# A change to a kernel

A Trainium2 kernel in Tile for eight cores. Each change is traced through the code before it is run; then its result is given, and at the end why.

## The inputs

From the reference program:

~~~python
kernel_name = 'mk_adaln_d2_jaxref_r4_6d753e'
~~~

The reference program's inputs, by name, type and shape, before any split over the cores:

~~~text
L0_attn_X: bfloat16 [2, 2048, 256]
L0_attn_W_q: bfloat16 [256, 256]
L0_attn_W_k: bfloat16 [256, 256]
L0_attn_W_v: bfloat16 [256, 256]
L0_attn_W_o: bfloat16 [256, 256]
L0_ffn_gate_w: bfloat16 [8, 256]
L0_ffn_expert_w: bfloat16 [8, 256, 256]
L0_c: bfloat16 [2, 256]
L0_wmod: bfloat16 [256, 1536]
L1_attn_key: bfloat16 [512, 4, 256]
L1_attn_value: bfloat16 [512, 4, 256]
L1_attn_u_w: bfloat16 [512, 256]
L1_attn_u_b: bfloat16 [512]
L1_attn_v_w: bfloat16 [512, 256]
L1_attn_v_b: bfloat16 [512]
L1_attn_o_w: bfloat16 [256, 512]
L1_attn_o_b: bfloat16 [256]
L1_attn_pos: bfloat16 [8, 511]
L1_attn_zero: bfloat16 [8, 1]
L1_attn_neg: bfloat16 [8, 511]
L1_ffn_ln_w: bfloat16 [256]
L1_ffn_Wg: bfloat16 [256, 8]
L1_ffn_bg: bfloat16 [8]
L1_ffn_W1a: bfloat16 [8, 256, 1024]
L1_ffn_b1a: bfloat16 [8, 1024]
L1_ffn_W1b: bfloat16 [8, 256, 1024]
L1_ffn_b1b: bfloat16 [8, 1024]
L1_ffn_W2: bfloat16 [8, 1024, 256]
L1_ffn_b2: bfloat16 [8, 256]
L1_c: bfloat16 [2, 256]
L1_wmod: bfloat16 [256, 1536]
~~~

## The kernel

This version passes the check below.

~~~python
import contextlib
import numpy as np
import ml_dtypes
import concourse.bass as bass
import concourse.tile as tile
from concourse import mybir
from concourse.kernels.custom_comms.mesh import tile_mesh_allgather_device, tile_mesh_alltoall_device
F32 = mybir.dt.float32
BF = mybir.dt.bfloat16
AF = mybir.ActivationFunctionType
OP = mybir.AluOpType
AX = mybir.AxisListType
RG = [list(range(8))]
NPBF = ml_dtypes.bfloat16
def input_shard_spec():
    hg = ("core_b", "hbm")
    return {
        "L0_attn_W_q": (hg, None),
        "L0_attn_W_k": (hg, None),
        "L0_attn_W_v": (hg, None),
    }
def _consts():
    perm = np.zeros((64, 3 * 128 + 64), np.float32)
    for h in range(4):
        for d in range(16):
            src = 16 * h + d
            rot_src = 16 * h + (d ^ 1)
            sgn = -1.0 if d % 2 == 0 else 1.0
            perm[src, 32 * h + d] = 1.0
            perm[rot_src, 32 * h + 16 + d] = sgn
            for r in range(2):
                perm[src, 128 + 32 * h + 16 * r + d] = 1.0
                perm[rot_src, 256 + 32 * h + 16 * r + d] = sgn
    perm[:, 384:] = np.eye(64)
    theta = 10000.0 ** (-2.0 * np.arange(8, dtype=np.float32) / 16)
    ang = np.arange(2048, dtype=np.float32)[None, :] * theta[:, None].astype(np.float32)
    cos, sin = np.cos(ang), np.sin(ang)
    tq = np.zeros((128, 2048), np.float32)
    tck = np.zeros((128, 2048), np.float32)
    tsk = np.zeros((128, 2048), np.float32)
    for h in range(4):
        for d in range(16):
            tq[32 * h + d] = cos[d // 2]
            tq[32 * h + 16 + d] = sin[d // 2]
            for r in range(2):
                tck[32 * h + 16 * r + d] = cos[d // 2]
                tsk[32 * h + 16 * r + d] = sin[d // 2]
    rope = np.stack([tq, tck, tsk], 1)
    ident = np.eye(128, dtype=np.float32)
    tri = (np.arange(128)[None, :] >= np.arange(128)[:, None]).astype(np.float32)
    tri4 = np.concatenate([tri, tri], 1)
    ones = np.ones((128, 128), np.float32)
    zz = np.zeros((128, 128), np.float32)
    c128 = np.concatenate([ident, tri4, ones, zz, ident, zz], 1)
    sel = np.zeros((8, 8 * 128 + 512), np.float32)
    for e in range(8):
        sel[e, e * 128 : (e + 1) * 128] = 1.0
        sel[e, 1024 + e * 64 : 1024 + (e + 1) * 64] = 1.0
    neg = -1e30 * (np.arange(128)[None, :] > np.arange(128)[:, None]).astype(np.float32)
    hsel = np.repeat(np.eye(4, dtype=np.float32), 32, 0)
    gd = np.concatenate([neg, neg.T, hsel], 1)
    rev = np.tile(8.0 - np.arange(8, dtype=np.float32), (128, 4))
    return perm, rope, c128, sel, rev, gd
def kernel(tc, ins, outs):
    nc = tc.nc
    V, S, G, T = nc.vector, nc.scalar, nc.gpsimd, nc.tensor
    out = outs[0]
    perm_np, rope_np, c128_np, sel_np, rev_np, gd_np = _consts()
    perm_d = nc.inline_tensor(perm_np.astype(NPBF), name="perm_c")
    rope_d = nc.inline_tensor(rope_np.astype(NPBF), name="rope_c")
    c128_d = nc.inline_tensor(c128_np.astype(NPBF), name="c128_c")
    sel_d = nc.inline_tensor(sel_np.astype(NPBF), name="sel_c")
    gd_d = nc.inline_tensor(gd_np.astype(NPBF), name="gd_c")
    rev_d = nc.inline_tensor(rev_np[:, :16].copy(), name="rev_c")
    pid_d = nc.inline_tensor((np.arange(8) // 4).astype(np.float32).reshape(8, 1), name="pid_c")
    pid = nc.sync.partition_id()
    with contextlib.ExitStack() as es:
        cp = es.enter_context(tc.sbuf_pool(name="cp", bufs=1))
        ps = es.enter_context(tc.psum_pool(name="ps", bufs=4))
        po = es.enter_context(tc.psum_pool(name="po", bufs=3))
        wk = es.enter_context(tc.sbuf_pool(name="wkb", bufs=1))
        ea = contextlib.ExitStack()
        ap = ea.enter_context(tc.sbuf_pool(name="ap", bufs=1))
        wa_ = ea.enter_context(tc.sbuf_pool(name="wka", bufs=2))
        def big(shape, dt=F32):
            return ps.tile(shape, dt, tag="S", name="psS")
        def gen(shape, dt=F32):
            return po.tile(shape, dt, tag="g", name="psG")
        def ld(eng, shape, src, name, dt=BF, pool=None):
            t = (pool or cp).tile(shape, dt, name=name)
            eng.dma_start(t[:], src)
            return t
        def bc(ap2, shape):
            return ap2.rearrange("p (a o) -> p a o", o=1).broadcast_to(shape)
        X = ins["L0_attn_X"]
        xb = X[bass.ds(pid // 4, 1)].rearrange("b (t p) d -> p (b t) d", p=128)
        def slot(tag, n=6144):
            return cp.tile([128, n], BF, tag=tag, name=tag)
        bh = slot("slot_bh", 8192)
        batch_x = bh[:, 0:4096].rearrange("p (a b) -> p a b", a=16)
        hT = bh[:, 4096:8192].rearrange("p (a b) -> p a b", a=2)
        rope = slot("slot_rope")[:, :].rearrange("p (a b) -> p a b", a=3)
        wmall = slot("slot_wm")
        wts = slot("slot_wts")
        wmv = [ins[f"L{l}_wmod"].rearrange("(k p) f -> p k f", p=128) for l in range(2)]
        cT = [ap.tile([128, 2, 2], BF, name=f"cT{l}") for l in range(2)]
        wm = [wmall[:, 3072 * l : 3072 * l + 3072].rearrange("p (a b) -> p a b", a=2) for l in range(2)]
        nc.sync.dma_start(batch_x[:, 0:4, :], xb[:, 0:4, :])
        for l in range(2):
            for b in range(2):
                nc.scalar.dma_start(cT[l][:, :, b : b + 1], ins[f"L{l}_c"][b].rearrange("(k p o) -> p k o", p=128, o=1))
        nc.gpsimd.dma_start(wm[0][:, :, 0:512], wmv[0][:, :, 0:512])
        c128 = ld(nc.sync, [128, 896], c128_d[:, :], "c128")
        wq = ld(nc.gpsimd, [64, 256], ins["L0_attn_W_q"][:, :], "wq", pool=ap)
        wkk = ld(nc.gpsimd, [64, 256], ins["L0_attn_W_k"][:, :], "wkk", pool=ap)
        wv = ld(nc.gpsimd, [64, 256], ins["L0_attn_W_v"][:, :], "wv", pool=ap)
        perm = ld(nc.sync, [64, 448], perm_d[:, :], "perm", pool=ap)
        gd = ld(nc.gpsimd, [128, 260], gd_d[:, :], "gd", pool=ap)
        pidp = ap.tile([128, 1], F32, name="pidp")
        nc.sync.dma_start(pidp[:], pid_d[bass.ds(pid, 1), :].to_broadcast([128, 1]))
        nc.sync.dma_start(rope[:, :, 0:512], rope_d[:, :, 0:512])
        for q in range(1, 4):
            nc.sync.dma_start(batch_x[:, 4 * q : 4 * q + 4, :], xb[:, 4 * q : 4 * q + 4, :])
            nc.sync.dma_start(rope[:, :, q * 512 : (q + 1) * 512], rope_d[:, :, q * 512 : (q + 1) * 512])
        nc.sync.dma_start(wm[0][:, :, 512:1536], wmv[0][:, :, 512:1536])
        nc.sync.dma_start(wm[1], wmv[1])
        xo = cp.tile([128, 2, 2, 256], BF, name="xo")
        xr = X.rearrange("b (j r p) d -> r p j b d", j=2, r=8)
        for j in range(2):
            nc.sync.dma_start(xo[:, j], xr[bass.ds(pid, 1)][0, :, j])
        sel = ld(nc.sync, [8, 1536], sel_d[:, :], "sel")
        wo = ld(nc.sync, [128, 2, 256], ins["L0_attn_W_o"].rearrange("(k p) d -> p k d", p=128), "wo", pool=ap)
        gw = ld(nc.sync, [8, 256], ins["L0_ffn_gate_w"][:, :], "gw", pool=ap)
        ew = wts[:, 0:4096].rearrange("p (e k h) -> p e k h", e=8, k=2)
        nc.sync.dma_start(ew, ins["L0_ffn_expert_w"].rearrange("e (k p) h -> p e k h", p=128))
        rev = ld(nc.sync, [128, 2, 8], rev_d[:, :].rearrange("p (a b) -> p a b", a=2), "rev", F32)
        uw = wts[:, 4096:5120].rearrange("p (k h) -> p k h", k=4)
        nc.sync.dma_start(uw, ins["L1_attn_u_w"].rearrange("(k p) h -> p k h", p=128))
        vw = wts[:, 5120:6144].rearrange("p (k h) -> p k h", k=4)
        nc.sync.dma_start(vw, ins["L1_attn_v_w"].rearrange("(k p) h -> p k h", p=128))
        ow = ld(nc.sync, [128, 2, 512], ins["L1_attn_o_w"].rearrange("(k p) h -> p k h", p=128), "ow", pool=ap)
        rows = ap.tile([16, 128], BF, name="rows")
        nc.sync.dma_start(rows[0:4], ins["L1_attn_u_b"].rearrange("(m p) -> m p", p=128))
        nc.sync.dma_start(rows[4:8], ins["L1_attn_v_b"].rearrange("(m p) -> m p", p=128))
        nc.sync.dma_start(rows[8:10], ins["L1_ffn_ln_w"].rearrange("(m p) -> m p", p=128))
        zpn = ap.tile([8, 3], BF, name="zpn")
        nc.sync.dma_start(zpn[:, 0:1], ins["L1_attn_zero"][:, :])
        nc.sync.dma_start(zpn[:, 1:2], ins["L1_attn_pos"][:, 0:1])
        nc.sync.dma_start(zpn[:, 2:3], ins["L1_attn_neg"][:, 0:1])
        ob = ld(nc.sync, [1, 256], ins["L1_attn_o_b"].rearrange("(o f) -> o f", o=1), "ob")
        bg = ld(nc.sync, [1, 8], ins["L1_ffn_bg"].rearrange("(o f) -> o f", o=1), "bg")
        wg = ld(nc.sync, [128, 2, 8], ins["L1_ffn_Wg"].rearrange("(k p) e -> p k e", p=128), "wg")
        b1 = ap.tile([128, 128], BF, name="b1")
        nc.sync.dma_start(b1[0:64], ins["L1_ffn_b1a"].rearrange("e (m p) -> (e m) p", p=128))
        nc.sync.dma_start(b1[64:128], ins["L1_ffn_b1b"].rearrange("e (m p) -> (e m) p", p=128))
        b2 = ld(nc.sync, [8, 256], ins["L1_ffn_b2"][:, :], "b2")
        w1a, w1b, w2 = [], [], []
        def load_expert(e, t):
            w1a.append(t[:, 0:2048].rearrange("p (k f) -> p k f", k=2))
            w1b.append(t[:, 2048:4096].rearrange("p (k f) -> p k f", k=2))
            w2.append(t[:, 4096:6144].rearrange("p (k f) -> p k f", k=8))
            nc.sync.dma_start(w1a[e], ins["L1_ffn_W1a"][e].rearrange("(k p) f -> p k f", p=128))
            nc.sync.dma_start(w1b[e], ins["L1_ffn_W1b"][e].rearrange("(k p) f -> p k f", p=128))
            nc.sync.dma_start(w2[e], ins["L1_ffn_W2"][e].rearrange("(k p) f -> p k f", p=128))
        ident = c128[:, 0:128]
        tri2 = c128[:, 128:384].rearrange("p (a b) -> p a b", a=2)
        ones = c128[:, 384:512]
        def idpad(k):
            return c128[:, 640 - 128 * k : 896 - 128 * k]
        half = cp.tile([128, 4], F32, name="half")
        V.memset(half[:], 0.5)
        econ = cp.tile([128, 2], F32, name="econ")
        V.memset(econ[:], float(np.e))
        mhalf = cp.tile([128, 4], F32, name="mhalf")
        V.memset(mhalf[:], -0.5)
        order = es.enter_context(contextlib.ExitStack())
        order.enter_context(tc.manual_schedule(engines={mybir.EngineType.DVE}))
        def ln_apply(dst, src, n, wkp, nm):
            for _ in ln_steps(dst, src, n, wkp, nm):
                pass
        def ln_steps(dst, src, n, wkp, nm):
            st = wkp.tile([128, n, 6], F32, name=f"st{nm}")
            mv = wkp.tile([128, n, 2], F32, name=f"mv{nm}")
            rs = wkp.tile([128, n], F32, name=f"rs{nm}")
            for i in range(n):
                V.bn_stats(st[:, i, :], src[:, i, :])
                V.bn_aggr(mv[:, i, :], st[:, i, :])
            V.tensor_scalar(rs[:], mv[:, :, 1], 1e-5, None, OP.add)
            G.tensor_tensor(rs[:], rs[:], mhalf[:, 0:n], OP.pow)
            yield 0
            for i in range(n):
                V.tensor_scalar(dst[:, i, :], src[:, i, :], mv[:, i, 0:1], rs[:, i : i + 1], OP.subtract, OP.mult)
        xns, lns = {}, {}
        def ln_stats(q):
            xns[q] = wa_.tile([128, 4, 256], BF, name="xn", bufs=2)
            lns[q] = ln_steps(xns[q], batch_x[:, 4 * q : 4 * q + 4, :], 4, wa_, "a")
            next(lns[q])
        def ln_finish(q):
            for _ in lns[q]:
                pass
        ln_stats(0)
        sil = []
        for l in range(2):
            th = ap.tile([128, 2, 2], F32, name=f"th{l}")
            S.activation(th[:], cT[l][:], AF.Tanh, scale=0.5)
            sf = ap.tile([128, 2, 2], F32, name=f"sf{l}")
            cf = ap.tile([128, 2, 2], F32, name=f"cf{l}")
            V.tensor_scalar(cf[:], cT[l][:], 0.5, None, OP.mult)
            V.scalar_tensor_tensor(sf[:], th[:], 1.0, cf[:], OP.add, OP.mult)
            sh = ap.tile([128, 2, 2], BF, name=f"sh{l}")
            V.tensor_copy(sh[:], sf[:])
            sl = ap.tile([128, 2, 2], BF, name=f"sl{l}")
            V.tensor_sub(sl[:], sf[:], sh[:])
            sil.append((sh, sl))
        modT = [cp.tile([128, 12, 2], F32, name=f"modT{l}") for l in range(2)]
        def mods(l, c0, c1):
            pm = gen([128, 12, 2])
            for ch in range(c0, c1):
                n = 0
                for k in range(2):
                    for part in sil[l]:
                        T.matmul(pm[:, ch, :], lhsT=wm[l][:, k, ch * 128 : (ch + 1) * 128], rhs=part[:, k, :],
                                 start=(n == 0), stop=(n == 3))
                        n += 1
            V.tensor_copy(modT[l][:, c0:c1, :], pm[:, c0:c1, :])
            for ch in (2, 8):
                if c0 <= ch < c1:
                    V.tensor_scalar(modT[l][:, ch : ch + 2, :], modT[l][:, ch : ch + 2, :], 1.0, None, OP.add)
            for ch in (4, 10):
                if c0 <= ch < c1:
                    g = modT[l][:, ch : ch + 2, :]
                    sgn = ap.tile([128, 2, 2], F32, name=f"sgn{l}{ch}")
                    mag = ap.tile([128, 2, 2], F32, name=f"mag{l}{ch}")
                    V.tensor_scalar(sgn[:], g, 0.0, 2.0, OP.is_ge, OP.mult)
                    V.tensor_scalar(mag[:], g, -1.0, 0.25, OP.mult, OP.max)
                    V.tensor_tensor(mag[:], mag[:], g, OP.max)
                    V.scalar_tensor_tensor(g, sgn[:], 1.0, mag[:], OP.subtract, OP.mult)
        mods(0, 0, 4)
        dm = ap.tile([128, 4], F32, name="dm")
        ma = ap.tile([128, 4], F32, name="ma")
        V.tensor_sub(dm[:], modT[0][:, 0:4, 1], modT[0][:, 0:4, 0])
        V.scalar_tensor_tensor(ma[:], dm[:], pidp[:, 0:1], modT[0][:, 0:4, 0], OP.mult, OP.add)
        wqT = ap.tile([128, 2, 448], BF, name="wqT")
        for k in range(2):
            pw = gen([128, 448])
            T.matmul(pw[:, 0:128], lhsT=wq[:, k * 128 : (k + 1) * 128], rhs=perm[:, 0:128], start=True, stop=True)
            T.matmul(pw[:, 128:384], lhsT=wkk[:, k * 128 : (k + 1) * 128], rhs=perm[:, 128:384], start=True, stop=True)
            T.matmul(pw[:, 384:448], lhsT=wv[:, k * 128 : (k + 1) * 128], rhs=perm[:, 384:448], start=True, stop=True)
            S.copy(wqT[:, k, :], pw[:])
        ln_finish(0)
        ln_stats(1)
        qT = ap.tile([128, 2048], BF, name="qT")
        kTm = ap.tile([128, 4, 2048], BF, name="kTm")
        fb = ap.tile([128, 8, 64], BF, name="fb")
        nm = ap.tile([128, 2, 16, 4], F32, name="nm")
        for lo in (512, 1024, 1536):
            G.memset(kTm[:, :, lo : lo + 512], 0.0)
        va = ap.tile([128, 16, 4, 17], BF, name="va")
        G.memset(va[:, :, :, 16:17], 1.0)
        for lo, hi in ((0, 512),):
            for h in range(4):
                S.copy(kTm[:, h, lo:hi].rearrange("p (a b) -> p a b", b=128), c128[:, 512:640].rearrange("p (o f) -> p o f", o=1).broadcast_to([128, (hi - lo) // 128, 128]))
        snd = [cp.tile([128, 8, 64], BF, name=f"snd{j}") for j in range(2)]
        rcv = [cp.tile([128, 8, 64], BF, name=f"rcv{j}") for j in range(2)]
        pnorm = {}
        def stage_a(q):
            sl = slice(q * 512, (q + 1) * 512)
            xn = xns[q]
            pts = []
            for k in range(2):
                pt = gen([128, 512], BF)
                for i in range(4):
                    T.transpose(pt[:, i * 128 : (i + 1) * 128], xn[:, i, k * 128 : (k + 1) * 128], ident)
                pts.append(pt)
            for k in range(2):
                if q == 0:
                    S.activation(hT[:, k, sl], pts[k][:], AF.Identity, bias=ma[:, k : k + 1], scale=ma[:, 2 + k : 3 + k])
                else:
                    V.tensor_scalar(hT[:, k, sl], pts[k][:], ma[:, 2 + k : 3 + k], ma[:, k : k + 1], OP.mult, OP.add)
            yield 1.8
            k1 = wa_.tile([128, 512], F32, name="k1", bufs=1)
            k2 = wa_.tile([128, 512], F32, name="k2", bufs=1)
            for r, dst in ((1, k1), (2, k2), (0, None)):
                pq = gen([128, 512])
                for k in range(2):
                    T.matmul(pq[:], lhsT=wqT[:, k, 128 * r : 128 * r + 128], rhs=hT[:, k, sl], start=(k == 0), stop=(k == 1))
                V.tensor_mul(dst[:] if dst is not None else qT[:, sl], pq[:], rope[:, r, sl])
                if r == 2:
                    kc = wa_.tile([128, 512], BF, name="kc", bufs=2)
                    V.tensor_add(kc[:], k1[:], k2[:])
                yield 0.6
            pv = gen([128, 4, 64])
            for i in range(4):
                t = 4 * q + i
                for k in range(2):
                    T.matmul(pv[:, i, :], lhsT=hT[:, k, t * 128 : (t + 1) * 128], rhs=wqT[:, k, 384:448], start=(k == 0), stop=(k == 1))
            if q == 0:
                S.copy(va[:, 4 * q : 4 * q + 4, :, 0:16], pv[:].rearrange("p i (h d) -> p i h d", h=4))
            else:
                V.tensor_copy(va[:, 4 * q : 4 * q + 4, :, 0:16], pv[:].rearrange("p i (h d) -> p i h d", h=4))
            for h in range(4):
                V.tensor_copy(kTm[32 * h : 32 * h + 32, h, sl], kc[32 * h : 32 * h + 32, :])
            ready_a.add(q)
            if q < 3:
                ln_finish(q + 1)
            if q < 2:
                ln_stats(q + 2)
            if q == 1:
                G.memset(fb[:], 0.0)
            sqs = []
            for src in (qT[:, sl], kc[:]):
                sq = wa_.tile([128, 512], BF, name="sq", bufs=2)
                V.tensor_mul(sq[:], src, src)
                sqs.append(sq)
            yield 2.6
            pn = gen([128, 2, 4, 4])
            for i in range(2):
                for t in range(4):
                    T.matmul(pn[:, i, t, :], lhsT=sqs[i][:, t * 128 : (t + 1) * 128], rhs=gd[:, 256:260], start=True, stop=True)
            V.tensor_copy(nm[:, :, 4 * q : 4 * q + 4, :], pn[:])
            yield 0.8
        def guard():
            nx = ap.tile([128, 2, 4], BF, name="nx")
            V.tensor_reduce(nx[:], nm[:].rearrange("p i t h -> p i h t"), AX.X, OP.max)
            yield 0.6
            pn = gen([4, 2, 128], BF)
            for i in range(2):
                T.transpose(pn[:, i, :], nx[:, i, :], ident)
            n2 = ap.tile([4, 2], F32, name="n2")
            V.tensor_reduce(n2[:], pn[:], AX.X, OP.max)
            npd = ap.tile([4, 1], BF, name="npd")
            V.tensor_tensor(npd[:], n2[:, 0:1], n2[:, 1:2], OP.mult)
            yield 1.2
            pn = gen([128, 1])
            T.matmul(pn[:], lhsT=ones[0:4, :], rhs=npd[:], start=True, stop=True)
            okf = ap.tile([128, 1], F32, name="okf")
            V.tensor_scalar(okf[:], pn[:], 2.0 * 16.0 * 3600.0, None, OP.is_le)
            flg = ap.tile([128, 1], mybir.dt.int32, name="flg")
            V.tensor_scalar(flg[:], okf[:], -1.0, 1.0, OP.mult, OP.add)
            flags.append(flg)
            yield 0.6
        def true_max(qc):
            mn = wa_.tile([128, 4, 4], BF, name="mn", bufs=1)
            mc = wa_.tile([128, 5], F32, name="mc")
            pt = gen([4, 512], BF)
            for i in range(4):
                qt = 4 * qc + i
                for h in range(4):
                    nch = qt // 4 + 1
                    for c in range(nch):
                        nk = min(512, (qt + 1) * 128 - 512 * c)
                        sp = gen([128, 512])
                        full = nk - 128 if c == nch - 1 else nk
                        qs = qT[:, qt * 128 : (qt + 1) * 128]
                        if full:
                            T.matmul(sp[:, 0:full], lhsT=qs, rhs=kTm[:, h, 512 * c : 512 * c + full], start=True, stop=True)
                        if full < nk:
                            T.matmul(sp[:, full:nk], lhsT=qs, rhs=kTm[:, h, qt * 128 : (qt + 1) * 128], start=True, stop=False)
                            T.matmul(sp[:, full:nk], lhsT=ident, rhs=gd[:, 0:128], start=False, stop=True)
                        V.tensor_reduce(mc[:, c : c + 1], sp[:, 0:nk], AX.X, OP.max)
                    V.tensor_reduce(mc[:, 4:5], mc[:, 0:nch], AX.X, OP.max)
                    V.tensor_scalar(mn[:, i, h : h + 1], mc[:, 4:5], -1.0, None, OP.mult)
                T.transpose(pt[:, i * 128 : (i + 1) * 128], mn[:, i, :], ident)
            mT = wa_.tile([4, 512], BF, name="mTq", bufs=1)
            V.tensor_copy(mT[:], pt[:])
            return mT
        LAG = 3
        def attn(chunks, mTs=None, dsts=None, done=None):
            pend = []
            o = {}
            def pv(item):
                qc, kt, h, q0, pT, first, last = item
                if first:
                    o[qc] = gen([128, 4, 4, 17]) if mTs else po.tile([128, 4, 4, 17], F32, tag="o", name="psO", bufs=1)
                for qt in range(q0, 4 * qc + 4):
                    T.matmul(o[qc][:, qt - 4 * qc, h, :], lhsT=pT[:, (qt - q0) * 128 : (qt - q0 + 1) * 128], rhs=va[:, kt, h, :],
                             start=(first and qt == q0), stop=(kt == qt), skip_group_check=True)
                if last:
                    rc = wa_.tile([128, 4, 4], F32, name="rc")
                    V.reciprocal(rc[:], o[qc][:, :, :, 16])
                    dst = dsts[qc // 2]
                    for i in range(4):
                        V.tensor_tensor(dst[:, (qc % 2) * 4 + i, :].rearrange("p (h d) -> p h d", h=4), o[qc][:, i, :, 0:16],
                                        bc(rc[:, i, :], [128, 4, 16]), OP.mult)
                    if done:
                        done(qc)
            for qc in chunks:
                mT = mTs(qc) if mTs else None
                n = 4 * qc + 4
                for kt in range(n):
                    q0 = max(kt, 4 * qc)
                    w = (4 * qc + 4 - q0) * 128
                    for h in range(4):
                        sp = gen([128, 512]) if mTs else big([128, 512])
                        diag = kt >= 4 * qc
                        if diag:
                            T.matmul(sp[:, 0:128], lhsT=ident, rhs=gd[:, 128:256], start=True, stop=False, skip_group_check=True)
                        T.matmul(sp[:, 0:w], lhsT=kTm[:, h, kt * 128 : (kt + 1) * 128], rhs=qT[:, q0 * 128 : q0 * 128 + w],
                                 start=not diag, stop=(mT is None), skip_group_check=True)
                        if mT is not None:
                            T.matmul(sp[:, 0:w], lhsT=sel[0:4, h * 128 : (h + 1) * 128], rhs=mT[:, 512 - w : 512], start=False, stop=True,
                                     skip_group_check=True)
                        pT = wa_.tile([128, 512], BF, tag="pTf" if mTs else "pT", name="pT", bufs=2 if mTs else 6)
                        S.activation(pT[:, 0:w], sp[:, 0:w], AF.Exp, scale=0.25)
                        pend.append((qc, kt, h, q0, pT, kt == 0 and h == 0, kt == n - 1 and h == 3))
                        if len(pend) > LAG:
                            pv(pend.pop(0))
                        yield None
            while pend:
                pv(pend.pop(0))
        def exchange(j):
            tile_mesh_alltoall_device(tc, rcv[j][:], snd[j][:], replica_groups=RG)
        def tr_group(blocks, dst):
            n = len(blocks)
            c = dst.shape[-1]
            for i in range(0, n, 8):
                g = min(8, n - i)
                pt = gen([128, 8, c], BF)
                for q in range(g):
                    blk = blocks[i + q]
                    r = blk.shape[0]
                    T.transpose(pt[:, q, :], blk, ident[0:r, 0:r])
                V.tensor_copy(dst[:, i : i + g, :], pt[:, 0:g, :])
                yield 1.2
        woT = cp.tile([128, 4, 128], BF, name="woT")
        ewT = cp.tile([128, 32, 128], BF, name="ewT")
        uwT = cp.tile([128, 8, 128], BF, name="uwT")
        vwT = cp.tile([128, 8, 128], BF, name="vwT")
        owT = cp.tile([128, 8, 128], BF, name="owT")
        gwT = cp.tile([128, 2, 8], BF, name="gwT")
        rT = cp.tile([128, 10], F32, name="rT")
        rTh = cp.tile([128, 10], F32, name="rTh")
        b1T = cp.tile([128, 2, 8, 8], F32, name="b1T")
        mixd = cp.tile([128, 4, 3, 128], BF, name="mixd")
        mbc = [cp.tile([128, 6, 2, 256], BF, name=f"mbc{l}") for l in range(2)]
        def prep_bcast(l, c):
            dgs = []
            for b in range(2):
                for k in range(2):
                    dg = wa_.tile([128, 128], BF, name="dg", bufs=8)
                    V.tensor_scalar(dg[:], ident, modT[l][:, 2 * c + k, b : b + 1], None, OP.mult)
                    dgs.append(dg)
            yield 1.8
            pg = gen([128, 2, 256])
            for b in range(2):
                for k in range(2):
                    T.matmul(pg[:, b, k * 128 : (k + 1) * 128], lhsT=ones, rhs=dgs[2 * b + k][:], start=True, stop=True)
            V.tensor_copy(mbc[l][:, c], pg[:])
        def prep0():
            yield from tr_group([wo[:, ke, kd * 128 : (kd + 1) * 128] for kd in range(2) for ke in range(2)], woT[:])
            marks.add("p_wo")
            yield from tr_group([gw[:, k * 128 : (k + 1) * 128] for k in range(2)], gwT[:])
            mods(0, 4, 12)
            yield 1.5
            for c in (2, 3, 4):
                yield from prep_bcast(0, c)
            marks.add("p_bc0")
            yield from prep_bcast(0, 5)
            marks.add("p_bc0b")
            yield from tr_group([ew[:, e, kf, kh * 128 : (kh + 1) * 128] for e in range(8) for kh in range(2) for kf in range(2)], ewT[:])
            marks.add("p_ew")
        def prep1():
            mods(1, 0, 12)
            yield 1.5
            for c in (0, 1):
                yield from prep_bcast(1, c)
            marks.add("p_bc1")
            yield from tr_group([vw[:, m, kh * 128 : (kh + 1) * 128] for kh in range(2) for m in range(4)], vwT[:])
            yield from tr_group([uw[:, m, kh * 128 : (kh + 1) * 128] for kh in range(2) for m in range(4)], uwT[:])
            pt = gen([128, 10], BF)
            T.transpose(pt[:], rows[0:10, :], ident[0:10, 0:10])
            V.tensor_copy(rT[:], pt[:])
            V.tensor_scalar(rTh[:], rT[:], 0.5, None, OP.mult)
            marks.add("p_uv")
            yield from prep_bcast(1, 2)
            marks.add("p_bc1b")
            pc = gen([128, 4, 3])
            for m in range(4):
                T.matmul(pc[:, m, :], lhsT=sel[:, 1024 + m * 128 : 1024 + (m + 1) * 128], rhs=zpn[:], start=True, stop=True)
            coef = ap.tile([128, 4, 3], F32, name="coef")
            V.tensor_copy(coef[:], pc[:])
            for m in range(4):
                for j in range(3):
                    V.tensor_scalar(mixd[:, m, j, :], ident, coef[:, m, j : j + 1], None, OP.mult)
            yield 1.0
            marks.add("p_mix")
            yield from tr_group([ow[:, me, kf * 128 : (kf + 1) * 128] for kf in range(4) for me in range(2)], owT[:])
            marks.add("p_ow")
            for c in (3, 4, 5):
                yield from prep_bcast(1, c)
            pt = gen([128, 128], BF)
            T.transpose(pt[:], b1[:], ident)
            V.tensor_copy(b1T[:].rearrange("p a b c -> p (a b c)"), pt[:])
        marks = set()
        sides = []
        clock = [0.0]
        def step_side(sd):
            g = sd[1]
            try:
                r = next(g)
            except StopIteration:
                sides.remove(sd)
                return
            if isinstance(r, str):
                sd[2] = r
            else:
                sd[0] = clock[0] + r
        def run_ready():
            for sd in list(sides):
                n = 0
                while sd in sides and sd[0] <= clock[0] and n < 20:
                    if sd[2] is not None:
                        if sd[2] not in marks:
                            break
                        sd[2] = None
                    step_side(sd)
                    n += 1
        def advance():
            live = [sd for sd in sides if sd[2] is None or sd[2] in marks]
            assert live, [sd[2] for sd in sides]
            clock[0] = max(clock[0], min(sd[0] for sd in live))
            run_ready()
        def add_side(g, delay=0.0):
            sides.append([clock[0] + delay, g, None])
        def flush(key=None):
            while sides and (key is None or key not in marks):
                advance()
        def load_some(items):
            for e, tag, n in items:
                load_expert(e, slot(tag, n))
        ready_a = set()
        flags = []
        def ln_mod(src, l, cs, nm):
            h = wk.tile([128, 2, 256], BF, name=f"h{nm}")
            yield from ln_steps(h, src, 2, wk, "b")
            V.tensor_mul(h[:], h[:], mbc[l][:, cs + 1])
            V.tensor_add(h[:], h[:], mbc[l][:, cs])
            return h
        def evac(j, d, p):
            if j == 0:
                V.tensor_copy(d, p)
            else:
                S.copy(d, p)
        def transp_pe(h):
            pt = gen([128, 2, 256], BF)
            for k in range(2):
                for b in range(2):
                    T.transpose(pt[:, k, b * 128 : (b + 1) * 128], h[:, b, k * 128 : (k + 1) * 128], ident)
            return pt
        def meansq(h):
            ss = wk.tile([128, 2], F32, name="ss")
            junk = wk.tile([128, 256], BF, name="junk")
            for b in range(2):
                V.scalar_tensor_tensor(junk[:], h[:, b, :], 1.0 / 256, h[:, b, :], OP.mult, OP.mult, accum_out=ss[:, b : b + 1])
            return ss
        def first_max(lg, nm):
            mx = wk.tile([128, 2], F32, name=f"mx{nm}")
            V.tensor_reduce(mx[:], lg[:], AX.X, OP.max)
            msk = wk.tile([128, 2, 8], F32, name=f"msk{nm}")
            V.tensor_tensor(msk[:], lg[:], bc(mx[:], [128, 2, 8]), OP.is_ge)
            V.tensor_mul(msk[:], msk[:], rev[:])
            m2 = wk.tile([128, 2], F32, name=f"m2{nm}")
            V.tensor_reduce(m2[:], msk[:], AX.X, OP.max)
            oh = wk.tile([128, 2, 8], F32, name=f"oh{nm}")
            V.tensor_tensor(oh[:], rev[:], bc(m2[:], [128, 2, 8]), OP.is_equal)
            return mx, oh
        dres = {}
        def chain(j):
            pt = gen([128, 2, 256], BF)
            for k in range(2):
                for b in range(2):
                    T.transpose(pt[:, k, b * 128 : (b + 1) * 128], rcv[j][:, 4 * b + 2 * k : 4 * b + 2 * k + 2, :], ident)
            aT = wk.tile([128, 2, 256], BF, name="aT")
            evac(j, aT[:], pt[:])
            yield 1.0
            if j == 0:
                yield "p_wo"
            pj = gen([128, 2, 256])
            for b in range(2):
                for k in range(2):
                    T.matmul(pj[:, b, :], lhsT=aT[:, k, b * 128 : (b + 1) * 128], rhs=woT[:, 2 * k : 2 * k + 2, :], start=(k == 0), stop=(k == 1))
            if j == 0:
                yield "p_bc0"
            x1 = wk.tile([128, 2, 256], F32, name="x1")
            V.tensor_mul(x1[:], pj[:], mbc[0][:, 2])
            V.tensor_add(x1[:], x1[:], xo[:, j])
            h2 = yield from ln_mod(x1, 0, 3, "2")
            yield 5.5
            pt = transp_pe(h2)
            h2T = wk.tile([128, 2, 256], BF, name="h2T")
            evac(j, h2T[:], pt[:])
            yield 1.0
            pl = gen([128, 2, 8])
            for b in range(2):
                for k in range(2):
                    T.matmul(pl[:, b, :], lhsT=h2T[:, k, b * 128 : (b + 1) * 128], rhs=gwT[:, k, :], start=(k == 0), stop=(k == 1))
            lg = wk.tile([128, 2, 8], F32, name="lg0")
            V.tensor_copy(lg[:], pl[:])
            _, oh = first_max(lg, "a")
            ohb = wk.tile([128, 2, 8], BF, name="ohb")
            V.tensor_copy(ohb[:], oh[:])
            yield 2.0
            pm_ = gen([8, 256], BF)
            for b in range(2):
                T.transpose(pm_[:, b * 128 : (b + 1) * 128], ohb[:, b, :], ident)
            mT = wk.tile([8, 256], BF, name="mT")
            V.tensor_copy(mT[:], pm_[:])
            yield 0.8
            if j == 0:
                yield "p_ew"
            pf = gen([128, 2, 256])
            pbs = {}
            def pb_(e):
                pbs[e] = gen([128, 256])
                T.matmul(pbs[e][:], lhsT=sel[:, e * 128 : (e + 1) * 128], rhs=mT[:], start=True, stop=True)
            hes = {}
            pb_(0)
            for b in range(2):
                for k in range(2):
                    T.matmul(pf[:, b, :], lhsT=h2T[:, k, b * 128 : (b + 1) * 128], rhs=idpad(k), start=(b == 0 and k == 0), stop=False, skip_group_check=True)
            yield 0.3
            for e in range(9):
                if e < 8:
                    hes[e] = wk.tile([128, 2, 256], BF, name="he", bufs=3)
                    V.tensor_tensor(hes[e][:], h2T[:], pbs[e][:].rearrange("p (o f) -> p o f", o=1).broadcast_to([128, 2, 256]), OP.mult)
                if e < 7:
                    pb_(e + 1)
                if e > 0:
                    for b in range(2):
                        for k in range(2):
                            T.matmul(pf[:, b, :], lhsT=hes[e - 1][:, k, b * 128 : (b + 1) * 128], rhs=ewT[:, 4 * (e - 1) + 2 * k : 4 * (e - 1) + 2 * k + 2, :],
                                     start=False, stop=(e == 8 and k == 1), skip_group_check=True)
                yield 0.75
            x2 = wk.tile([128, 2, 256], F32, name="x2")
            if j == 0:
                yield "p_bc0b"
            V.tensor_mul(x2[:], pf[:], mbc[0][:, 5])
            V.tensor_add(x2[:], x2[:], x1[:])
            if j == 0:
                yield "p_bc1"
            h3 = yield from ln_mod(x2, 1, 0, "3")
            ms = meansq(h3)
            r = wk.tile([128, 2], F32, name="r3")
            G.tensor_tensor(r[:], ms[:], half[:, 0:2], OP.pow)
            yield 0
            V.tensor_scalar(r[:], r[:], 1e-8, None, OP.add)
            V.reciprocal(r[:], r[:])
            xq = wk.tile([128, 2, 256], BF, name="xq")
            for b in range(2):
                V.tensor_scalar(xq[:, b, :], h3[:, b, :], r[:, b : b + 1], None, OP.mult)
            base = wk.tile([128, 2, 256], F32, name="base")
            if j == 0:
                yield 3.0
                yield "p_bc1b"
            nc.gpsimd.tensor_mul(base[:], h3[:], mbc[1][:, 2])
            nc.gpsimd.tensor_add(base[:], base[:], x2[:])
            yield 5.0 if j == 0 else 8.0
            pt = transp_pe(xq)
            xqT = wk.tile([128, 2, 256], BF, name="xqT")
            evac(j, xqT[:], pt[:])
            yield 1.0
            if j == 0:
                yield "p_uv"
            uT = wk.tile([128, 4, 256], BF, name="uT", bufs=1)
            vT = wk.tile([128, 4, 256], BF, name="vT", bufs=1)
            for (dst, wT, boff) in ((vT, vwT, 4), (uT, uwT, 0)):
                for mp in range(2):
                    pu = gen([128, 2, 256])
                    th = wk.tile([128, 2, 256], BF, name="th")
                    av = wk.tile([128, 2, 256], BF, name="av")
                    for mm in range(2):
                        m = 2 * mp + mm
                        for k in range(2):
                            T.matmul(pu[:, mm, :], lhsT=wT[:, 4 * k + m, :], rhs=xqT[:, k, :], start=(k == 0), stop=(k == 1))
                    for mm in range(2):
                        m = 2 * mp + mm
                        if j == 0:
                            S.activation(th[:, mm, :], pu[:, mm, :], AF.Tanh, bias=rTh[:, boff + m : boff + m + 1], scale=0.5)
                            V.tensor_scalar(av[:, mm, :], pu[:, mm, :], rT[:, boff + m : boff + m + 1], None, OP.add)
                        else:
                            S.activation(dst[:, m, :], pu[:, mm, :], AF.Silu, bias=rT[:, boff + m : boff + m + 1])
                    if j == 0:
                        V.scalar_tensor_tensor(dst[:, 2 * mp : 2 * mp + 2, :], th[:], 1.0, av[:], OP.add, OP.mult)
                    yield 1.0
            uy = wk.tile([128, 4, 256], BF, name="uy", bufs=1)
            if j == 0:
                yield "p_mix"
            for mp in range(2):
                py = gen([128, 2, 256])
                for mm in range(2):
                    m = 2 * mp + mm
                    v0, v1 = vT[:, m, 0:128], vT[:, m, 128:256]
                    T.matmul(py[:, mm, 0:128], lhsT=mixd[:, m, 0, :], rhs=v0, start=True, stop=False)
                    T.matmul(py[:, mm, 0:128], lhsT=mixd[:, m, 2, :], rhs=v1, start=False, stop=True)
                    T.matmul(py[:, mm, 128:256], lhsT=mixd[:, m, 0, :], rhs=v1, start=True, stop=False)
                    T.matmul(py[:, mm, 128:256], lhsT=mixd[:, m, 1, :], rhs=v0, start=False, stop=True)
                V.scalar_tensor_tensor(uy[:, 2 * mp : 2 * mp + 2, :], py[:], 0.25 if j == 0 else 1.0, uT[:, 2 * mp : 2 * mp + 2, :], OP.mult, OP.mult)
                yield 0.6
            yield 0.6
            if j == 0:
                yield "p_ow"
            pz = gen([128, 2, 256])
            for b in range(2):
                for m in range(4):
                    T.matmul(pz[:, b, :], lhsT=uy[:, m, b * 128 : (b + 1) * 128], rhs=owT[:, 2 * m : 2 * m + 2, :], start=(m == 0), stop=False)
                T.matmul(pz[:, b, :], lhsT=ones[0:1, :], rhs=ob[:], start=False, stop=True)
            x3 = wk.tile([128, 2, 256], F32, name="x3", bufs=2)
            V.tensor_mul(x3[:], pz[:], mbc[1][:, 2])
            V.tensor_add(x3[:], x3[:], base[:])
            if j == 0:
                yield "prep"
            h4 = yield from ln_mod(x3, 1, 3, "4")
            ms = meansq(h4)
            r4 = wk.tile([128, 2], F32, name="r4")
            V.tensor_scalar(r4[:], ms[:], float(np.finfo(np.float32).eps), None, OP.add)
            G.tensor_tensor(r4[:], r4[:], mhalf[:, 0:2], OP.pow)
            yield 0
            xn = wk.tile([128, 2, 256], BF, name="xnm")
            for b in range(2):
                V.tensor_scalar(xn[:, b, :], h4[:, b, :], r4[:, b : b + 1], None, OP.mult)
            yield 8.5
            pt = transp_pe(xn)
            xmT = wk.tile([128, 2, 256], BF, name="xmT", bufs=2)
            for k in range(2):
                if j == 0:
                    V.tensor_scalar(xmT[:, k], pt[:, k], rT[:, 8 + k : 9 + k], None, OP.mult)
                else:
                    S.mul(xmT[:, k], pt[:, k], rT[:, 8 + k : 9 + k])
            dres[j] = [x3, xmT, None, None]
            marks.add(f"xm{j}")
            yield 1.2
            pl = gen([128, 2, 8])
            for b in range(2):
                for k in range(2):
                    T.matmul(pl[:, b, :], lhsT=xmT[:, k, b * 128 : (b + 1) * 128], rhs=wg[:, k, :], start=(k == 0), stop=False)
                T.matmul(pl[:, b, :], lhsT=ones[0:1, :], rhs=bg[:], start=False, stop=True)
            lg = wk.tile([128, 2, 8], F32, name="lg")
            V.tensor_copy(lg[:], pl[:])
            m1, oh1 = first_max(lg, "b")
            lgm = wk.tile([128, 2, 8], F32, name="lgm")
            V.scalar_tensor_tensor(lgm[:], oh1[:], -1e30, lg[:], OP.mult, OP.add)
            m2, oh2 = first_max(lgm, "c")
            df = wk.tile([128, 2], F32, name="df")
            V.tensor_sub(df[:], m2[:], m1[:])
            wa = wk.tile([128, 2], F32, name="wa")
            G.tensor_tensor(wa[:], econ[:], df[:], OP.pow)
            yield 0
            V.tensor_scalar(wa[:], wa[:], 1.0, None, OP.add)
            V.reciprocal(wa[:], wa[:])
            wb = wk.tile([128, 2], F32, name="wb")
            V.tensor_scalar(wb[:], wa[:], -1.0, 1.0, OP.mult, OP.add)
            we = wk.tile([128, 2, 8], F32, name="we", bufs=2)
            V.tensor_tensor(oh1[:], oh1[:], bc(wa[:], [128, 2, 8]), OP.mult)
            V.tensor_tensor(oh2[:], oh2[:], bc(wb[:], [128, 2, 8]), OP.mult)
            V.tensor_add(we[:], oh1[:], oh2[:])
            web = wk.tile([128, 2, 8], BF, name="web")
            V.tensor_copy(web[:], we[:])
            yield 5.5
            pm_ = gen([8, 256], BF)
            for b in range(2):
                T.transpose(pm_[:, b * 128 : (b + 1) * 128], web[:, b, :], ident)
            weT = wk.tile([8, 256], BF, name="weT")
            V.tensor_copy(weT[:], pm_[:])
            yield 0.8
            pa = gen([128, 2, 256])
            for b in range(2):
                T.matmul(pa[:, b, :], lhsT=weT[:, b * 128 : (b + 1) * 128], rhs=b2[:], start=True, stop=True)
            acc = wk.tile([128, 2, 256], F32, name="acc", bufs=2)
            evac(j, acc[:], pa[:])
            dres[j][2] = we
            dres[j][3] = acc
            marks.add(f"acc{j}")
        def moe(j):
            x3, xmT, _, _ = dres[j]
            hhs, pys = {}, {}
            def second(e, n):
                if n == 0:
                    pys[e] = po.tile([128, 2, 256], F32, tag="o", name="psY", bufs=1)
                b, f0 = n // 4, 2 * (n % 4)
                for f in (f0, f0 + 1):
                    T.matmul(pys[e][:, b, :], lhsT=hhs[e][:, f, b * 128 : (b + 1) * 128], rhs=w2[e][:, f, :], start=(f == 0), stop=(f == 7))
                if n == 7:
                    we, acc = dres[j][2], dres[j][3]
                    for b in range(2):
                        V.scalar_tensor_tensor(acc[:, b, :], pys[e][:, b, :], we[:, b, e : e + 1], acc[:, b, :], OP.mult, OP.add)
            todo = []
            for e in range(8):
                hhs[e] = bp.tile([128, 8, 256], BF, name="hh", bufs=3)
                for f in range(8):
                    fs = slice(f * 128, (f + 1) * 128)
                    pab = big([128, 2, 256])
                    for wi, w in enumerate((w1a[e], w1b[e])):
                        for k in range(2):
                            T.matmul(pab[:, wi, :], lhsT=w[:, k, fs], rhs=xmT[:, k, :], start=(k == 0), stop=(k == 1))
                    sa = bp.tile([128, 256], BF, name="sa", bufs=3)
                    S.activation(sa[:], pab[:, 0, :], AF.Silu, bias=b1T[:, 0, e, f : f + 1])
                    V.scalar_tensor_tensor(hhs[e][:, f, :], pab[:, 1, :], b1T[:, 1, e, f : f + 1], sa[:], OP.add, OP.mult)
                    todo.append((e, f))
                    if len(todo) > 10:
                        if f"acc{j}" not in marks:
                            yield f"acc{j}"
                        second(*todo.pop(0))
                    yield 0.79
            for it in todo:
                second(*it)
        ov = out.rearrange("b (j r p) d -> p b j r d", j=2, r=8)
        def emit(j):
            x3, _, _, acc = dres[j]
            x4 = bp.tile([128, 2, 256], BF, name="x4")
            V.tensor_mul(acc[:], acc[:], mbc[1][:, 5])
            V.tensor_add(x4[:], acc[:], x3[:])
            ev = bp.tile([128, 8, 2, 256], BF, name="ev")
            tile_mesh_allgather_device(tc, ev[:].rearrange("p r b d -> p r (b d)"), x4[:].rearrange("p b d -> p (b d)"), "R p f -> S p R f", replica_groups=RG)
            for b in range(2):
                nc.sync.dma_start(ov[:, b, j], ev[:, :, b, :])
        def load_some(items):
            for e, tag, n in items:
                load_expert(e, slot(tag, n))
        def weave_moe(j):
            for m in moe(j):
                if isinstance(m, str):
                    while m not in marks:
                        advance()
                else:
                    clock[0] += m
                run_ready()
        def run(g):
            for _ in g:
                pass
        run(stage_a(0))
        at = attn(range(4), None, snd)
        EARLY = 54
        def units(n):
            for _ in range(n):
                next(at)
        run(stage_a(1))
        units(16)
        run(stage_a(2))
        run(stage_a(3))
        run(guard())
        order.close()
        units(32)
        run(prep0())
        units(EARLY - 48)
        unsafe = nc.values_load(flags[0][0:1, 0:1], min_val=0, max_val=1)
        with tc.If(unsafe > 0):
            for qc in range(4):
                run(attn([qc], true_max, [snd[0], fb]))
        exchange(0)
        load_some([(0, "slot_w0", 6144), (1, "slot_rope", 6144), (2, "slot_bh", 8192)])
        run(prep1())
        load_some([(3, "slot_wm", 6144), (4, "slot_wts", 6144)])
        run(chain(0))
        for _ in at:
            pass
        V.copy_predicated(snd[1][:].rearrange("p a b -> p (a b)"), flags[0][:].broadcast_to([128, 512]), fb[:].rearrange("p a b -> p (a b)"))
        exchange(1)
        ea.close()
        bp = es.enter_context(tc.sbuf_pool(name="bp", bufs=1, reuse_waits="tile"))
        for e in range(5, 8):
            load_expert(e, bp.tile([128, 6144], BF, name=f"late{e}"))
        add_side(chain(1), 0.0)
        weave_moe(0)
        flush("xm1")
        emit(0)
        weave_moe(1)
        emit(1)
~~~

## The check

Each version is built for the chip and then run in the instruction-level simulator with its race detector on. The run must end, and the outputs must be finite and agree with the reference within bounds. A version can fail by a data race, a semaphore race, a deadlock, NaN or inf, wrong values, a read of memory that it has not written, or a refusal by the build. The simulator fills memory that was never written with NaN and refuses most reads of bytes that still belong to an earlier tile. Tile gives a tile its slot at its first write; tiles of one tag take their slots in the order in which the code first writes them, while other ready work may be reordered; a deadlock over slots is found when the kernel is built. The race detector takes semaphore waits and drains, with what follows from them, as order. Queue order serves between TensorE's matmuls and transposes, except in the row-tile case below; on another engine it does not order a compute instruction's write after an earlier compute instruction's read, whatever the distance. It also counts as data races, when nothing orders them, two engines on one PSUM bank and 32-partition quadrant, reads included; two matmuls from different row tiles of one tiling mode into one bank and quadrant; and two Pool instructions in which different Q7 cores both read or both write the same 16 partitions, the cores being counted from each operand's start partition. A wait on an engine's compute instruction covers its earlier compute instructions. Most reads of SBUF or PSUM bytes last written under another tensor's name are refused, padding included.

## Change 1, to the kernel above

~~~diff
--- before.py
+++ after.py
@@ -840,17 +840,21 @@
         run(guard())
         order.close()
         units(32)
+        units(4)
         run(prep0())
-        units(EARLY - 48)
         unsafe = nc.values_load(flags[0][0:1, 0:1], min_val=0, max_val=1)
         with tc.If(unsafe > 0):
             for qc in range(4):
                 run(attn([qc], true_max, [snd[0], fb]))
         exchange(0)
         load_some([(0, "slot_w0", 6144), (1, "slot_rope", 6144), (2, "slot_bh", 8192)])
-        run(prep1())
+        marks.update(("p_wo", "p_bc0", "p_ew", "p_bc0b"))
+        rest = prep1()
+        for r in chain(0):
+            while isinstance(r, str) and r not in marks:
+                if next(rest, None) is None:
+                    marks.add("prep")
         load_some([(3, "slot_wm", 6144), (4, "slot_wts", 6144)])
-        run(chain(0))
         for _ in at:
             pass
         V.copy_predicated(snd[1][:].rearrange("p a b -> p (a b)"), flags[0][:].broadcast_to([128, 512]), fb[:].rearrange("p a b -> p (a b)"))
~~~

### Trace

1. The diff by hunk.
 - `units(4)` now runs before `run(prep0())`, and `units(EARLY - 48)`, six units, is removed from after it. It touches tags `S`, `pT`, `o`, and `snd[0]`.
 - `marks.update(...)` adds four names.
 - `run(prep1())` and `run(chain(0))` become one loop that advances `rest = prep1()` when `chain(0)` yields an unmet name. It touches tags `g` and `dg`, and everything `prep1` writes.
 - `load_some([(3, "slot_wm"...), (4, "slot_wts"...)])` now follows `chain(0)` in the code.

2. Is `snd[0]` complete before `exchange(0)` at 52 units instead of 54? Chunk 0 has 4 kt × 4 heads = 16 units and chunk 1 has 8 × 4 = 32, so the last item of chunk 1 is number 48. `if len(pend) > LAG` pops item n-3 at unit n, before the yield. Unit 51 pops item 48, whose `last` branch writes `snd[0]` rows 4 to 7. Rows 0 to 3 came at unit 19. Unit 52 pops item 49, the first of chunk 2. All of `snd[0]` is therefore written by the code before the exchange, with one unit to spare.

3. What stays live across `prep0`, the `If` and the chain? `o[2]` holds the single `o` slot from unit 52, and items 50 to 52 hold three of six `pT` slots. `prep0` uses only `gen` (tag `g`) and `dg`. The `If` body uses `gen` for its output tile because `mTs` is set, and `pTf`. The chain uses `gen`. No later writer asks for `o` before the remaining units finish it; `psY` comes in `weave_moe`. The eight banks are 4 `S`, 3 `g` and 1 `o`, unchanged.

4. Does the driving loop end? `prep1` yields 1.5, 1.8, 1.2 or 1.0, never None, so `next(rest, None) is None` means exhausted. First string: `"p_wo"`, already present, and truly produced because `run(prep0())` finished; the same holds for `p_bc0`, `p_ew`, `p_bc0b`. `"p_bc1"` advances `rest` through `mods(1, 0, 12)` and two `prep_bcast` calls; the mark is set in the step that reaches the first `vwT` yield. The last string, `"prep"`, drains `rest` and sets the mark. Every awaited name is one that `prep1` adds, so no infinite loop at build.

5. Is any `prep1` product read before it is written?
 - h3 reads `mbc[1]` 0 and 1: after `p_bc1`.
 - `base` reads `mbc[1][:, 2]`: after `p_bc1b`, which follows `p_uv` in `prep1`.
 - `vwT`, `uwT`, `rT`, `rTh`: after `p_uv`, set below the write of `rTh`.
 - `mixd`: after `p_mix`, set below its twelve writes.
 - `owT`: after `p_ow`.
 - h4 reads `mbc[1]` 3 and 4: after `"prep"`.
 `b1T` and `mbc[1]` 5 are used only later, in `moe` and `emit`. Each read has its writer earlier in the code, so Tile sees a plain read-after-write.

6. Could interleaving exhaust the three `g` slots? Live tiles matter only where `rest` really advances. At `p_bc1`, `pf` has been consumed by `V.tensor_mul(x2[:], pf[:]...)`. At `p_bc1b` no `g` tile of the chain is open, since `transp_pe` comes after. At `p_mix` the last `pu` was read; at `p_ow` the last `py`; at `prep` the `pz` was read into `x3`. The tight place, `pf` with two `pbs`, has only `p_bc0b` nearby, already met, so no `prep1` tile falls between. On the other side, `tr_group` yields after its copy, and `prep_bcast` yields with only four `dg` open out of eight. No cycle arises.

7. Do the moved loads overwrite live data? `slot_wm` is read by `mods(1, ...)`; `slot_wts` by the `uw` and `vw` transposes. `rest` is exhausted at `"prep"`, hence before the loads in code. Appends still go 0, 1, 2, 3, 4, then 5 to 7 after `ea.close()`. Slot release covers all accessors.

8. Do engines or banks meet newly? PE writes and VectorE copies alternate on `g` tiles, and the Trainium skill's PSUM page makes same-bank access by two engines the hazard; each tile here has its own bank and dependencies. The GpSimd operations are those of the chain, all starting at partition 0, and `prep1` adds none. No tile grows.

9. Weighing: the riskiest access is the exchange's read of `snd[0]` after only 52 units, closed by the pop of item 48 at unit 51. The next is `mbc[1]` in the chain, closed by the marks. The forecast is a pass.

Verdict before the run: it passes the check (chance of passing: 90 in 100).

### Result

The version passed the check.

## Why change 1 passed

A near version read memory that it had not written, or went out of bounds:

~~~text
concourse.bass_interp.WorkerFailure: Worker process crashed during simulation: 2 (exit code 1), 4 (exit code 1)
Worker 2 raised RuntimeError: Attempt to read data for sbuf tensor snd0_293 (id: 63) accessed memory that's uninitialized
(The other workers' errors are in this exception's `raised`, and on stderr.)
~~~

From that version to this one:

~~~diff
--- before.py
+++ after.py
@@ -841,4 +841,5 @@
         order.close()
         units(32)
+        units(4)
         run(prep0())
         unsafe = nc.values_load(flags[0][0:1, 0:1], min_val=0, max_val=1)
~~~

The change could most easily have broken at `exchange(0)`, which sends `snd[0]`. In `attn`, `if len(pend) > LAG` with `LAG = 3` makes unit n process item n-3. Chunk 0 gives 16 items and chunk 1 gives 32, so item 48 is the `last` item of chunk 1 and only its turn writes rows 4 to 7 of `snd[0]`; item 16 wrote rows 0 to 3 at unit 19.

The near version runs `units(16)` and `units(32)`, 48 in all. It stops after item 45, and items 46 to 48 wait in `pend` until `for _ in at`, which the code places after the exchange. Rows 4 to 7 therefore have no earlier writer unless the `If` body runs. The message agrees: a read of `snd0_293` met uninitialized data. The added `units(4)` brings the total to 52; unit 51 handles item 48, so both halves are written before the exchange in code order. Tile derives the dependency from that order.

The rule that unwritten memory may as a rule not be read comes from the check and the message; the count comes from the code. The interleaving of `prep1` with `chain(0)` holds because each awaited mark is set after the writes that it stands for.

On a chip. No chip run of this version is shown, and a pass in the simulator leaves that open.

The trace in hindsight. Step 2 decided it: 16 + 32 = 48 items, item 48 handled at unit 51 of 52; the recount agrees, and the near run confirms the danger.

Step 1 is false in "`marks.update(...)` adds four names": `prep0` has already added all four with its own `marks.add` calls, so the line changes nothing.

Step 3 is false in "`prep0` uses only `gen` (tag `g`) and `dg`": its `mods(0, 4, 12)` also writes the `sgn` and `mag` tiles of channels 4 and 10, from `ap`, and `prep0` writes `woT`, `gwT`, `ewT` and `mbc[0]`.

Step 4 is false in "Every awaited name is one that `prep1` adds": `"prep"` comes from the loop's `marks.add("prep")`, and `p_wo`, `p_bc0`, `p_ew` and `p_bc0b` from `prep0`, which `marks.update` only repeats. The loop still ends.

The pass settles the slot and build doubts of steps 6 and 7. The body of the all-to-all is not printed.

To carry over. When a change moves or trims steps of a generator that holds items back in a lag queue, count which item has really been processed before the consumer of its output, adding the lag to the items needed.
